# A change to a kernel

A Trainium2 kernel in raw Bass. Each change is traced through the code before it is run; then its result is given, and at the end why.

## The inputs

The reference program's inputs, by name, type and shape:

~~~text
L0_attn_a_u: float32 [1, 2048, 256]
L0_attn_a_W_in: float32 [1288, 256]
L0_attn_a_conv_w: float32 [768, 4]
L0_attn_a_conv_b: float32 [768]
L0_attn_a_dt_bias: float32 [8]
L0_attn_a_A_log: float32 [8]
L0_attn_a_Dp: float32 [8]
L0_attn_a_norm_w: float32 [512]
L0_attn_a_W_out: float32 [256, 512]
L0_attn_b_norm1_w: float32 [256]
L0_attn_b_left_W: float32 [256, 256]
L0_attn_b_left_b: float32 [256]
L0_attn_b_right_W: float32 [256, 256]
L0_attn_b_right_b: float32 [256]
L0_attn_b_conv_w: float32 [4, 256]
L0_attn_b_conv_b: float32 [256]
L0_attn_b_ga_W: float32 [256, 256]
L0_attn_b_ga_b: float32 [256]
L0_attn_b_gx_W: float32 [256, 256]
L0_attn_b_gx_b: float32 [256]
L0_attn_b_a_param: float32 [256]
L0_attn_b_out_W: float32 [256, 256]
L0_attn_b_out_b: float32 [256]
L0_attn_b_norm2_w: float32 [256]
L0_attn_b_up1_W: float32 [256, 768]
L0_attn_b_up1_b: float32 [768]
L0_attn_b_up2_W: float32 [256, 768]
L0_attn_b_up2_b: float32 [768]
L0_attn_b_down_W: float32 [768, 256]
L0_attn_b_down_b: float32 [256]
L0_ffn_router_w: float32 [256, 8]
L0_ffn_gate_w: float32 [8, 256, 512]
L0_ffn_up_w: float32 [8, 256, 512]
L0_ffn_down_w: float32 [8, 512, 256]
~~~

## The kernel

This version passes the check below. Parts that the changes do not touch are left out, as marked.

~~~python
from contextlib import ExitStack
import concourse.bass as bass
from concourse import mybir
F32 = mybir.dt.float32
I32 = mybir.dt.int32
U32 = mybir.dt.uint32
ALU = mybir.AluOpType
ACT = mybir.ActivationFunctionType
AX = mybir.AxisListType
P = 128
TOKENS, D = 2048, 256
KD = D // P
NT = TOKENS // P
NS = NT // 2
# ... lines 15 to 22 left out
E, FI = 8, 512
# ... lines 24 to 29 left out
def after(n):
    return START + (max(n, 0) if isinstance(n, int) else n)
def at(s, per, k=None):
    return after(s * per + (per if k is None else k))
# ... lines 34 to 110 left out
def router_stage(m, c, w, x, r, slots_in, tag, bank, x_wait, pe_wait_x, pe_wait_logits, pe_wait_rank):
# ... lines 112 to 142 left out
    def pe_R3(pe, s):
        pe_wait_rank(pe, s)
# ... lines 145 to 224 left out
    return {"pe": (pe_R1, pe_R2, pe_R3), "act": (act_R1, act_R2), "dve": (dve_R0, dve_R1, dve_R2, dve_R3),
            "pool": (pool_R0, pool_R2, pool_R3, pool_R4), "rows_read": xsT_done, "logits_read": er_done, "ranks_read": step_done,
            "ranks_read_after": lambda s: after(NR * s), "noted": noted}
def mamba_phase(nc, a, c, w, x, r, slots_in, x_loaded, load_router, prefetch):
    ident, tri_le, tri_gt, ones = c["ident"], c["tri_le"], c["tri_gt"], c["ones"]
    with ExitStack() as ctx:
# ... lines 231 to 244 left out
        xc_both = sb("xc", [P, 2, CB, ST])
        xc = [xc_both[:, q, :, :] for q in range(2)]
# ... lines 247 to 254 left out
        state = sb("state", [P, DI])
        zs, y, yg = (sb(n, [P, DI]) for n in ("zs", "y", "yg"))
        squares = sb("squares", [P, DI], mybir.dt.bfloat16)
        ygT = sb("ygT", [P, KI, P])
        ms, mse, rs = sb("ms", [P, 1]), sb("mse", [P, 1]), sb("rs", [P, 1])
        win_raw = xc_both[:, :, :, :].rearrange("p q b t -> p (q b t)")[:, 0:11 * D].rearrange("p (r d) -> p r d", d=D)
        wout_raw = L[:, :, :].rearrange("p h t -> p (h t)")[:, 0:2 * DI].rearrange("p (r i) -> p r i", i=DI)
        win_loaded = [sem(f"win_loaded{k}") for k in range(3)]
        win_ps, win_done = sem("win_ps"), sem("win_done")
        wout_loaded, wout_ps, wout_done = sem("wout_loaded"), sem("wout_ps"), sem("wout_done")
        par_loaded, par_done, waits_passed = sem("par_loaded"), sem("par_done"), sem("waits_passed")
        (stats_done, mv_done, veps_done, rstd_done, xn_done, xnT_ps, xnT_done, xbc_ps, xpre_done, tap0_done, conv_step,
         halo_done, tanh_done, xc_done, dt_ps, dt_raw_done, dt_exp_done, dt_step, tri_done, small_ps,
         decay_done) = (m.loop_sem("a_" + n) for n in (
             "stats_done mv_done veps_done rstd_done xn_done xnT_ps xnT_done xbc_ps xpre_done tap0_done conv_step "
             "halo_done tanh_done xc_done dt_ps dt_raw_done dt_exp_done dt_step tri_done small_ps decay_done").split())
        (xt_ps, cb_ps, D_ps, xt_done, bt_done, cbm_done, L_done, M_done, xdt_done, xw_done, xD_done, sdec_done,
         yoff_ps, z_ps, tz_done, zs_done, yd_ps, st_ps, S_done, y1_done, y2_done, y3_done, yg_done, sq_done, mse_done,
         rs_done, ygT_ps, ygT_done, out_ps, x_done) = (m.loop_sem("b_" + n) for n in (
             "xt_ps cb_ps D_ps xt_done bt_done cbm_done L_done M_done xdt_done xw_done xD_done sdec_done "
             "yoff_ps z_ps tz_done zs_done yd_ps st_ps S_done y1_done y2_done y3_done yg_done sq_done mse_done "
             "rs_done ygT_ps ygT_done out_ps x_done").split())
        NDT = 13
        R = router_stage(
            m, c, w, x, r, slots_in, "ra_", b[0],
# ... lines 280 to 286 stand in the diff
            for g, (r0, r1) in enumerate(((0, 4), (4, 8), (8, 11))):
                pe.wait_ge(win_loaded[g], 16 * (1 + (g == 2)))
                for k in range(KD):
                    for r in range(r0, r1):
                        n = min(P, DPROJ - r * P)
                        t = pe.transpose(b[1 + 2 * g + k][:, (r - r0) * P:(r - r0) * P + n],
                                         win_raw[0:n, r, k * P:(k + 1) * P], ident[0:n, 0:n])
                    t.then_inc(win_ps, 1)
            pe.wait_ge(wout_loaded, 16)
            for g, bank in enumerate((b[0], b[7])):
                for i in range(2):
                    for r in range(2):
                        ib = 2 * g + i
                        t = pe.transpose(bank[:, (2 * i + r) * P:(2 * i + r + 1) * P],
                                         wout_raw[:, r, ib * P:(ib + 1) * P], ident[:, :])
                t.then_inc(wout_ps, 1)
            pe.wait_ge(win_done, 6)
# ... lines 304 to 310 stand in the diff
                    last = pe.transpose(b[0][:, k * ST + t * P:k * ST + (t + 1) * P], xn[:, t, k * P:(k + 1) * P],
                                        ident[:, :])
            last.then_inc(xnT_ps, 1)
        def pe_xbc(pe, s, q, g):
            if g == 0:
                pe.wait_ge(xnT_done, at(s, 1))
                pe.wait_ge(tap0_done, at(s, 3, 0))
            elif g == 1:
                pe.wait_ge(decay_done, after(s))
            else:
                pe.wait_ge(tap0_done, at(s, 3, 1))
            bank = b[1 + g % 2]
            for j in range(2):
                col = XBC0 + (2 * g + j) * P
                for k in range(KD):
                    last = pe.matmul(bank[:, j * ST:(j + 1) * ST], winT[:, k, col:col + P], xnT[q][:, k, :],
                                     start=(k == 0), stop=(k == KD - 1))
            last.then_inc(xbc_ps, 1)
        def pe_dt(pe, s, q):
            pe.wait_ge(tap0_done, at(s, 3, 2))
            for t in range(2):
                for k in range(KD):
                    last = pe.matmul(b[2][:, t * NH:(t + 1) * NH], xnT[q][:, k, t * P:(t + 1) * P],
                                     winT[:, k, DT0:DPROJ], start=(k == 0), stop=(k == KD - 1))
            last.then_inc(dt_ps, 1)
        def pe_small(pe, s, q):
            pe.wait_ge(dt_step, at(s, NDT))
            pe.matmul(b[2][:, 32:48], tri_le[:, :], dA[:, :], start=True, stop=True)
            pe.matmul(b[2][:, 48:64], ones[:, :], dA[:, :], start=True, stop=True).then_inc(small_ps, 1)
        def pe_xt(pe, s, q, t):
            g = 2 * s + t
            pe.wait_ge(xc_done, at(s, 3, 2))
            pe.wait_ge(zs_done, after(g))
            for k in range(KI):
                last = pe.transpose(b[5][:, k * P:(k + 1) * P], xc[q][:, k, t * P:(t + 1) * P], ident[:, :])
            last.then_inc(xt_ps, 1)
        def pe_D(pe, s, q, t):
            g = 2 * s + t
            pe.wait_ge(tri_done, after(g + 1))
            pe.wait_ge(y2_done, after(g))
            for k in range(2):
                if k:
                    pe.wait_ge(S_done, after(g + 1))
                last = pe.matmul(b[3 + k][:, :], tri_gt[:, :], dA_tri[t][:, 4 * k:4 * k + 4, :].rearrange("p h t -> p (h t)"),
                                 start=True, stop=True)
            last.then_inc(D_ps, 1)
        def pe_yoff(pe, s, q, t):
            g = 2 * s + t
            pe.wait_ge(xc_done, at(s, 3))
            pe.wait_ge(S_done, after(g + 1))
            pe.wait_ge(y1_done, after(g))
            pe.matmul(b[7][:, :], xc[q][:, KI + 1, t * P:(t + 1) * P], state[:, :], start=True,
                      stop=True).then_inc(yoff_ps, 1)
        def pe_cb(pe, s, q, t):
            g = 2 * s + t
            pe.wait_ge(ygT_done, after(g))
            pe.transpose(b[6][:, 0:P], xc[q][:, KI, t * P:(t + 1) * P], ident[:, :])
            pe.matmul(b[6][:, P:2 * P], xc[q][:, KI, t * P:(t + 1) * P], xc[q][:, KI + 1, t * P:(t + 1) * P],
                      start=True, stop=True).then_inc(cb_ps, 1)
        def pe_z(pe, s, q, t):
            g = 2 * s + t
            pe.wait_ge(xt_done, after(g + 1))
            for k in range(KD):
                last = pe.matmul(b[5][:, :], xnT[q][:, k, t * P:(t + 1) * P], winT[:, k, 0:DI],
                                 start=(k == 0), stop=(k == KD - 1))
            last.then_inc(z_ps, 1)
        def pe_sums(pe, s, q, t):
            g = 2 * s + t
            pe.wait_ge(M_done, after(g + 1))
            pe.wait_ge(xdt_done, after(g + 1))
            for hd in range(NH):
                last = pe.matmul(b[3][:, hd * DH:(hd + 1) * DH], M[:, hd, :], xdt[:, hd * DH:(hd + 1) * DH],
                                 start=True, stop=True)
            last.then_inc(yd_ps, 1)
            pe.wait_ge(xw_done, after(g + 1))
            pe.wait_ge(bt_done, after(g + 1))
            pe.matmul(b[4][:, :], bt[:, :], xw[:, :], start=True, stop=True).then_inc(st_ps, 1)
        def pe_ygT(pe, s, t):
            g = 2 * s + t
            pe.wait_ge(yg_done, after(g + 1))
            pe.wait_ge(cbm_done, after(g + 1))
            for k in range(KI):
                last = pe.transpose(b[6][:, k * P:(k + 1) * P], yg[:, k * P:(k + 1) * P], ident[:, :])
            last.then_inc(ygT_ps, 1)
        def pe_out(pe, s, t):
# ... lines 396 to 401 stand in the diff
                pe.wait_ge(x_done, after(g))
                pe.wait_ge(R["logits_read"], after(s))
            for k in range(KI):
                last = pe.matmul(b[0][:, t * D:(t + 1) * D], ygT[:, k, :], woutT[:, k, :], start=(k == 0),
                                 stop=(k == KI - 1))
            last.then_inc(out_ps, 1)
        def pe_tile(pe, s, q, t, first=False):
# ... lines 409 to 441 stand in the diff
            R["pe"][2](pe, NS - 2)
            for piece in R["pe"]:
                piece(pe, NS - 1)
        def act_setup(act):
            act.wait_ge(par_loaded, 16 * 6)
            act.activation(neg_a[:, :], neg_a[:, :], ACT.Exp).then_inc(par_done, 1)
            for i in (0, 2, 4):
                act.wait_ge(win_ps, i + 1)
                act_copy_win(act, i)
            for g in range(2):
                act.wait_ge(wout_ps, g + 1)
                act.wait_ge(par_done, 2)
                for i in range(2):
                    act.activation(woutT[:, 2 * g + i, :], (b[0], b[7])[g][:, i * D:(i + 1) * D], ACT.Copy,
                                   scale=norm_w[:, 2 * g + i:2 * g + i + 1]).then_inc(wout_done, 1)
        def win_group(i):
            g, k = i // 2, i % 2
            n = (4 * P, 4 * P, DPROJ - 8 * P)[g]
            return winT[:, k, g * 4 * P:g * 4 * P + n], b[1 + i][:, 0:n]
        def act_copy_win(act, i):
            act.activation(*win_group(i), ACT.Copy).then_inc(win_done, 1)
        def act_A1(act, s, q):
            act.wait_ge(xnT_ps, at(s, 1))
            act.wait_ge(z_ps, after(2 * s - 2))
            act.activation(xnT[q][:, :, :].rearrange("p k t -> p (k t)"), b[0][:, :], ACT.Copy).then_inc(xnT_done, 1)
        def act_xbc(act, s, q, g):
            act.wait_ge(xbc_ps, at(s, 3, g + 1))
            act.wait_ge(halo_done, at(s, 3, g + 1))
            act.wait_ge(xc_done, at(s, 3, 0))
# ... lines 471 to 477 left out
        def act_tanh(act, s, q, g):
            blk = 2 * g
            act.wait_ge(conv_step, at(s, 18, 6 * g + 6))
            act.wait_ge(xc_done, at(s, 3, g - 1) if g else after(3 * s))
            act.activation(th[:, g % 2, :, :], h[:, blk:blk + 2, :], ACT.Tanh).then_inc(tanh_done, 1)
        def act_dt(act, s, q):
            act.wait_ge(dt_step, at(s, NDT, 2))
            act.activation(dtw[:, 2, :], dtw[:, 1, :], ACT.Exp).then_inc(dt_exp_done, 1)
        def act_decay(act, s, q):
            act.wait_ge(small_ps, at(s, 1))
            act.wait_ge(y1_done, after(2 * s - 2))
            act.wait_ge(sdec_done, after(2 * s - 2))
            act.activation(decay[q][:, :, :].rearrange("p a b -> p (a b)"), b[2][:, 32:64], ACT.Exp).then_inc(
                decay_done, 1)
        def act_xt_L(act, s, q, t):
            g = 2 * s + t
            act.wait_ge(xt_ps, after(g + 1))
            act.wait_ge(xdt_done, after(g))
            act.wait_ge(xD_done, after(g))
            act.activation(xt[:, :], b[5][:, :], ACT.Copy).then_inc(xt_done, 1)
            act.wait_ge(D_ps, after(g + 1))
            act.wait_ge(M_done, after(g))
            act.wait_ge(xw_done, after(g))
            for k in range(2):
                i = act.activation(L[:, 4 * k:4 * k + 4, :].rearrange("p h t -> p (h t)"), b[3 + k][:, :], ACT.Exp)
            i.then_inc(L_done, 1)
        def act_bt(act, s, q, t):
            g = 2 * s + t
            act.wait_ge(cb_ps, after(g + 1))
            act.wait_ge(st_ps, after(g))
            act.activation(bt[:, :], b[6][:, 0:P], ACT.Copy).then_inc(bt_done, 1)
        def act_z(act, s, q, t):
            g = 2 * s + t
            act.wait_ge(z_ps, after(g + 1))
            act.wait_ge(yg_done, after(g))
            act.activation(zs[:, :], b[5][:, :], ACT.Tanh, scale=0.5).then_inc(tz_done, 1)
        def act_sq(act, s, t):
            g = 2 * s + t
            act.wait_ge(yg_done, after(g + 1))
            act.wait_ge(mse_done, after(g))
            act.activation(squares[:, :], yg[:, :], ACT.Square, scale=0.5 * DI ** -0.5, accum_out=ms[:, :]).then_inc(
                sq_done, 1)
        def act_ygT(act, s, t):
            g = 2 * s + t
# ... lines 522 to 556 stand in the diff
            act_sq(act, NS - 1, 1)
            for piece in R["act"]:
                piece(act, NS - 1)
        def dve_setup(v):
            v.memset(state[:, :], 0.0).then_inc(S_done, 1)
            v.memset(r["prob"][:, NT:NT + 2], 0.0)
            v.memset(r["pos_i"][:, NT:NT + 2], 0)
            v.memset(xpre[:, :, 0:TAPS - 1], 0.0).then_inc(halo_done, 3)
            v.wait_ge(par_loaded, 16 * 6)
            v.tensor_scalar(conv_w[:, :, :], conv_w[:, :, :], 0.5, None, ALU.mult)
            v.tensor_scalar(conv_b[:, :], conv_b[:, :], 0.5, None, ALU.mult)
            v.tensor_scalar(norm_w[:, :], norm_w[:, :], 0.5, None, ALU.mult).then_inc(par_done, 1)
            v.wait_ge(par_done, 2)
            v.tensor_scalar(neg_a[:, :], neg_a[:, :], -1.0, None, ALU.mult).then_inc(par_done, 1)
            for i in (1, 3, 5):
                v.wait_ge(win_ps, i + 1)
                v.tensor_copy(*win_group(i)).then_inc(win_done, 1)
            v.wait_ge(par_done, 3)
        def dve_stats(v, s, q):
            wait_apart(v, waits_passed, rstd_done, after(s))
            for t in range(2):
                v.bn_stats(stats[:, t, :], x[:, bass.ds(2 * s + t, 1), :].rearrange("p a d -> p (a d)")).then_inc(
                    stats_done, 1)
            for t in range(2):
                wait_apart(v, waits_passed, stats_done, at(s, 2, t + 1))
                v.bn_aggr(mv[:, t, :], stats[:, t, :]).then_inc(mv_done, 1)
        def dve_xn(v, s, q):
            v.wait_ge(rstd_done, after(s + 1))
            v.wait_ge(xnT_ps, after(s))
            for t in range(2):
                v.tensor_scalar(xn[:, t, :], x[:, bass.ds(2 * s + t, 1), :].rearrange("p a d -> p (a d)"),
                                mv[:, t, 0:1], rstd[:, t, :], ALU.subtract, ALU.mult).then_inc(xn_done, 1)
# ... lines 589 to 601 left out
        def dve_silu(v, s, q, g):
            blk = 2 * g
            v.wait_ge(tanh_done, at(s, 3, g + 1))
            v.wait_ge(yoff_ps, after(2 * s - 2))
            v.scalar_tensor_tensor(out=xc[q][:, blk:blk + 2, :], in0=th[:, g % 2, :, :], scalar=1.0,
                                   in1=h[:, blk:blk + 2, :], op0=ALU.add, op1=ALU.mult).then_inc(xc_done, 1)
# ... lines 608 to 645 left out
        def dve_z(v, s, q, t):
            g = 2 * s + t
            v.wait_ge(tz_done, after(g + 1))
            v.scalar_tensor_tensor(out=zs[:, :], in0=zs[:, :], scalar=1.0, in1=b[5][:, :], op0=ALU.add,
                                   op1=ALU.mult).then_inc(zs_done, 1)
# ... lines 651 to 654 left out
            v.wait_ge(decay_done, after(s + 1))
            v.tensor_tensor(byhead(y[:, :]), byhead(b[7][:, :]), heads(decay[q][:, 0, t * NH:(t + 1) * NH], DH),
                            ALU.mult).then_inc(y1_done, 1)
        def dve_y(v, s, t):
            g = 2 * s + t
            v.wait_ge(yd_ps, after(g + 1))
            v.wait_ge(y3_done, after(g + 1))
            v.tensor_tensor(y[:, :], y[:, :], b[3][:, :], ALU.add).then_inc(y2_done, 1)
            v.wait_ge(st_ps, after(g + 1))
            v.wait_ge(sdec_done, after(g + 1))
            v.tensor_tensor(state[:, :], state[:, :], b[4][:, :], ALU.add).then_inc(S_done, 1)
            v.wait_ge(y2_done, after(g + 1))
            v.wait_ge(zs_done, after(g + 1))
            v.wait_ge(sq_done, after(g))
            v.wait_ge(ygT_ps, after(g))
            v.tensor_tensor(yg[:, :], y[:, :], zs[:, :], ALU.mult).then_inc(yg_done, 1)
        def dve_x(v, s, t):
            g = 2 * s + t
            v.wait_ge(out_ps, after(g + 1))
            v.wait_ge(rs_done, after(g + 1))
            xs = x[:, bass.ds(g, 1), :].rearrange("p a d -> p (a d)")
            v.scalar_tensor_tensor(out=xs, in0=b[0][:, t * D:(t + 1) * D], scalar=rs[:, :], in1=xs, op0=ALU.mult,
                                   op1=ALU.add).then_inc(x_done, 1)
        def dve_body(v, s, q, ahead=True, behind=2):
            n, nq = s + 1, 1 - q
# ... lines 680 to 697 stand in the diff
            if ahead:
# ... lines 699 to 722 stand in the diff
        def pool_A1(g_, s, q):
            g_.wait_ge(mv_done, at(s, 2))
            g_.tensor_tensor(veps[:, :, :], mv[:, :, 1:2], c["eps"][:, :].unsqueeze(2), ALU.add).then_inc(veps_done, 1)
            g_.wait_ge(veps_done, after(s + 1))
            g_.wait_ge(xn_done, after(2 * s))
            g_.tensor_tensor(rstd[:, :, :], veps[:, :, :], c["half_neg"][:, :].unsqueeze(2), ALU.pow).then_inc(
                rstd_done, 1)
        def pool_tri(g_, s, q):
            g_.wait_ge(dt_step, at(s, NDT))
            for t in range(2):
                g_.wait_ge(D_ps, after(2 * s - 1 + t))
                g_.tensor_tensor(dA_tri[t][:, :, :], tri_le[:, :].unsqueeze(1).to_broadcast([P, NH, P]),
                                 heads(dA[:, t * NH:(t + 1) * NH], P), ALU.mult).then_inc(tri_done, 1)
        def pool_tile(g_, s, q, t):
            g = 2 * s + t
            byhead = lambda ap: ap.rearrange("p (h d) -> p h d", h=NH)
            g_.wait_ge(L_done, after(g + 1))
            g_.wait_ge(xdt_done, after(g + 1))
            g_.wait_ge(st_ps, after(g))
            g_.tensor_tensor(byhead(xw[:, :]), byhead(xdt[:, :]), L[:, :, P - 1:P].to_broadcast([P, NH, DH]),
                             ALU.mult).then_inc(xw_done, 1)
            g_.wait_ge(S_done, after(g + 1))
            g_.wait_ge(yoff_ps, after(g + 1))
            g_.wait_ge(decay_done, after(s + 1))
            g_.tensor_tensor(byhead(state[:, :]), byhead(state[:, :]), heads(decay[q][:, 1, t * NH:(t + 1) * NH], DH),
                             ALU.mult).then_inc(sdec_done, 1)
            g_.tensor_tensor(byhead(xD[:, :]), byhead(xt[:, :]), heads(d_skip[:, :], DH), ALU.mult).then_inc(
                xD_done, 1)
            g_.wait_ge(xD_done, after(g + 1))
            g_.wait_ge(y1_done, after(g + 1))
            g_.tensor_tensor(y[:, :], y[:, :], xD[:, :], ALU.add).then_inc(y3_done, 1)
        def pool_xdt(g_, s, q, t):
            g = 2 * s + t
            byhead = lambda ap: ap.rearrange("p (h d) -> p h d", h=NH)
            g_.wait_ge(xt_done, after(g + 1))
            g_.wait_ge(dt_step, at(s, NDT))
            g_.wait_ge(yd_ps, after(g))
            g_.tensor_tensor(byhead(xdt[:, :]), byhead(xt[:, :]), heads(dt[q][:, t * NH:(t + 1) * NH], DH),
                             ALU.mult).then_inc(xdt_done, 1)
        def pool_rs(g_, s, t):
            g = 2 * s + t
            g_.wait_ge(sq_done, after(g + 1))
            g_.tensor_tensor(mse[:, :], ms[:, :], c["eps"][:, 0:1], ALU.add).then_inc(mse_done, 1)
            g_.wait_ge(mse_done, after(g + 1))
            g_.wait_ge(x_done, after(g))
            g_.tensor_tensor(rs[:, :], mse[:, :], c["half_neg"][:, 0:1], ALU.pow).then_inc(rs_done, 1)
# ... lines 769 to 796 stand in the diff
                piece(g_, NS - 1)
        def program(e, stage_a, body, end, before_loop=lambda: None):
            for piece in stage_a:
                piece(e, 0, 0)
            before_loop()
            body(e, 0, 0, behind=0)
            body(e, 1, 1, behind=1)
            with e.Fori(1, NS // 2 - 1) as i:
                body(e, 2 * i, 0)
                body(e, 2 * i + 1, 1)
            body(e, NS - 2, 0)
            body(e, NS - 1, 1, ahead=False)
            end(e)
        def group(fn, g):
            return lambda e, s, q: fn(e, s, q, g)
        m.start_loop_sems()
        with nc.Block() as block:
            @block.sync
            def _(sp):
                for g, (r0, r1) in ((1, (4, 8)), (2, (8, 10)), (0, (0, 4))):
                    sp.dma_start(win_raw[:, r0:r1, :],
                                 a["W_in"][r0 * P:r1 * P, :].rearrange("(r p) d -> p r d", p=P)).then_inc(win_loaded[g], 16)
                sp.dma_start(win_raw[0:NH, 10, :], a["W_in"][DT0:DPROJ, :]).then_inc(win_loaded[2], 16)
                sp.dma_start(wout_raw, a["W_out"].rearrange("(r p) i -> p r i", p=P)).then_inc(wout_loaded, 16)
                load_router(sp)
                for k in range(3):
                    sp.wait_ge(win_loaded[k], 16 * (1 + (k == 2)))
                sp.wait_ge(wout_loaded, 16)
                for t in range(4):
                    sp.wait_ge(x_loaded[t], 16)
                sp.wait_ge(par_loaded, 16 * 6)
                prefetch(sp)
            @block.tensor
# ... lines 830 to 836 stand in the diff
                for dst, src in ((conv_b, "conv_b"), (norm_w, "norm_w")):
                    act.dma_start(dst[:, :], a[src].rearrange("(r p) -> p r", p=P), allow_slow_non_contiguous=True).then_inc(par_loaded, 16)
                for dst, src in ((dt_bias, "dt_bias"), (neg_a, "A_log"), (d_skip, "Dp")):
                    act.dma_start(dst[:, :], a[src].partition_broadcast(P)).then_inc(par_loaded, 16)
                for t in range(4):
                    act.dma_start(x[:, 4 * t:4 * t + 4, :], a["u"][0, 4 * t * P:(4 * t + 4) * P, :].rearrange(
                        "(r p) d -> p r d", p=P)).then_inc(x_loaded[t], 16)
# ... lines 844 to 850 stand in the diff
                v.wait_ge(x_loaded[0], 16)
                def rest_of_x():
                    for t in range(1, 4):
                        v.wait_ge(x_loaded[t], 16)
                program(v, (dve_stats, dve_xn, group(dve_conv, 0), group(dve_conv, 1), group(dve_silu, 0), group(dve_silu, 1),
                            dve_dt, group(dve_conv, 2), group(dve_silu, 2)), dve_body, dve_end, rest_of_x)
                v.wait_ge(R["noted"], after(3 * NS))
            @block.gpsimd
            def _(g_):
                g_.wait_ge(par_loaded, 16 * 6)
                program(g_, (pool_A1, pool_tri), pool_body, pool_end)
        m.clear()
def moe_phase(nc, c, w, slots, slots_zeroed, x, r, rows_from, tag, prefetch, prepare):
    ident, ones, zeros = c["ident"], c["ones"], c["zeros"]
    slots_in, slots_out = slots
    with ExitStack() as ctx:
        m = Phase(nc, ctx)
        sb, sem, loop_sem = m.sb, m.sem, m.loop_sem
        b = m.banks(tag + "b")
        over, delta3 = sb(tag + "over", [P, E, NT]), sb(tag + "delta3", [P, NT, E])
        counts, need, spare, ends, first, delta = (sb(tag + n, [P, E]) for n in "counts need spare ends first delta".split())
        last, tile, past = sb(tag + "last", [P, 1]), sb(tag + "tile", [P, MAXT]), sb(tag + "past", [P, MAXT, E])
        expert, skip = sb(tag + "expert", [P, MAXT]), sb(tag + "skip", [P, MAXT])
        pos = sb(tag + "pos", [P, NT])
# ... lines 875 to 913 left out
        def dve_rows_out(v):
# ... lines 915 to 919 left out
            step(v.tensor_tensor(first[:, :], ends[:, :], need[:, :], ALU.subtract))
            step(v.scalar_tensor_tensor(out=delta[:, :], in0=first[:, :], scalar=float(P), in1=c["room"][:, :],
# ... lines 922 to 926 left out
        def fill_tails(q, first):
            q.wait_ge(group_step, NTAILS)
            for e in range(first, E, 2):
# ... lines 930 to 997 left out
        with nc.Block() as block:
# ... lines 999 to 1024 left out
            def _(sp):
                fill_tails(sp, 0)
                count = load_count(sp)
                sp.wait_ge(r["scattered"][rows_from], 32 * NS)
# ... lines 1029 to 1042 left out
        w[name] = m.sb("g_" + name, [P, rows // P, cols])
# ... lines 1044 to 1046 left out
        w[name] = m.sb("g_" + name, [P, n])
# ... lines 1048 to 1051 left out
        w[name] = m.sb("g_" + name, [P, D])
# ... lines 1053 to 1066 left out
def griffin_phase(nc, c, w, experts, x, r, slots):
    ident = c["ident"]
    with ExitStack() as ctx:
# ... lines 1070 to 1072 left out
        stats, mv, rstd, veps = (sb("g_" + n, s) for n, s in (
            ("stats", [P, 2, 6]), ("mv", [P, 2, 2]), ("rstd", [P, 2, 1]), ("veps", [P, 2, 1])))
# ... lines 1075 to 1079 left out
        tr, ti, a, tl, a2, u, hs = (sb("g_" + n, [P, KD, ST]) for n in "tr ti a tl a2 u hs".split())
# ... lines 1081 to 1089 left out
        names = ("stats_done mv_done norm_step xl_done xn_done xlb_done xdb_done xnT_ps xnT_done lr_ps left_done "
                 "rpre_done tap0_done conv_step halo_done gate_ps gates_done a_done tl_done a2_done q_done root_done "
                 "u_done b_done scan_done carry_done prod_done out_ps x1_done sq_done mse_done s2_done x1n_done "
                 "xadd_done x1nT_ps x1nT_done up_ps gl_done m_done down_ps x_done").split()
        S = {n: loop_sem("g_" + n) for n in names}
# ... lines 1095 to 1098 left out
        R = router_stage(m, c, experts, x, r, slots[0], "rg_", b[5],
                         x_wait=lambda v, s: v.wait_ge(S["x_done"], after(s + 1)),
                         pe_wait_x=lambda pe, s: None,
                         pe_wait_logits=lambda pe, s: None, pe_wait_rank=lambda pe, s: None)
        setup, exp_done, eps_made, passed_v, passed_g = (sem("g_" + n) for n in "setup exp_done eps_made passed_v passed_g".split())
# ... lines 1104 to 1117 left out
        def pe_A1(pe, s, q):
            pe.wait_ge(S["xn_done"], at(s, 2))
            pe_transposes(pe, b[0], xn, S["xnT_ps"])
            pe.wait_ge(S["xnT_done"], after(s + 1))
            pe.wait_ge(S["gates_done"], after(4 * s))
            pe_features(pe, b[1], "right_W", xnT).then_inc(S["lr_ps"], 1)
            pe_features(pe, b[2], "left_W", xnT).then_inc(S["lr_ps"], 1)
# ... lines 1125 to 1129 left out
        def pe_out(pe, s, q):
            pe.wait_ge(S["prod_done"], after(s + 1))
            pe.wait_ge(R["ranks_read"], R["ranks_read_after"](s - 1))
# ... lines 1133 to 1149 left out
        def pe_down(pe, s):
            pe.wait_ge(S["m_done"], at(s, KU))
            pe.wait_ge(S["x_done"], after(s))
# ... lines 1153 to 1157 left out
        def pe_body(pe, s, q, ahead, behind):
            R1, R2, R3 = R["pe"]
            pe_out(pe, s, q)
            if behind:
# ... lines 1162 to 1164 left out
            if behind:
                R1(pe, s - 1)
            if ahead:
                pe_A2(pe, s + 1, 1 - q)
            if behind:
                R2(pe, s - 1)
            pe_up(pe, s, KU // 2)
            if ahead > 1:
                pe_A1(pe, s + 2, q)
            if behind:
                R3(pe, s - 1)
        def pe_end(pe):
            pe_down(pe, NS - 1)
            for piece in R["pe"]:
                piece(pe, NS - 1)
        def act_A1(act, s, q):
            act.wait_ge(S["xnT_ps"], after(s + 1))
            act.wait_ge(S["lr_ps"], after(2 * s))
            act.activation(xnT[:, :, :].rearrange("p k t -> p (k t)"), b[0][:, :], ACT.Copy).then_inc(S["xnT_done"], 1)
# ... lines 1184 to 1216 left out
        def act_sq(act, s):
            act.wait_ge(S["x1_done"], after(s + 1))
            act.wait_ge(S["mse_done"], after(s))
            for t in range(2):
                act.activation(sq[:, t, :], x1[:, t, :], ACT.Square, scale=D ** -0.5, accum_out=ms[:, t:t + 1]).then_inc(
                    S["sq_done"], 1)
# ... lines 1223 to 1232 left out
        def act_body(act, s, q, ahead, behind):
            R1, R2 = R["act"]
            act_sq(act, s)
            act_x1T(act, s)
            act_up(act, s, 0)
            if behind:
                R1(act, s - 1)
            if ahead:
                act_A2(act, s + 1, 1 - q)
                act_A3(act, s + 1, 1 - q)
            if behind:
                R2(act, s - 1)
            if ahead:
                act_root(act, s + 1, 1 - q)
            act_up(act, s, KU // 2)
            if ahead > 1:
                act_A1(act, s + 2, q)
        def act_end(act):
            for piece in R["act"]:
                piece(act, NS - 1)
# ... lines 1253 to 1305 left out
        def dve_xn(v, s, q):
            v.wait_ge(S["xl_done"], at(s, 2))
            v.wait_ge(S["norm_step"], at(s, 6, 6))
            v.wait_ge(S["xnT_ps"], after(s))
            for t in range(2):
                v.tensor_scalar(xn[:, t, :], xl[:, t, :], s1[:, t, :], None, ALU.mult).then_inc(S["xn_done"], 1)
# ... lines 1312 to 1365 left out
        def dve_x(v, s):
            v.wait_ge(S["down_ps"], after(s + 1))
            v.wait_ge(S["xadd_done"], after(s + 1))
            v.tensor_tensor(xt2(s).rearrange("p t d -> p (t d)"), b[3][:, :], xt2(s).rearrange("p t d -> p (t d)"),
                            ALU.add).then_inc(S["x_done"], 1)
        def dve_body(v, s, q, ahead, behind):
            R0, R1, R2, R3 = R["dve"]
            dve_x1(v, s, q)
            if ahead > 1:
                dve_stats(v, s + 2, q)
            dve_x1n(v, s)
            if ahead:
                dve_conv(v, s + 1, 1 - q)
            if behind:
                dve_x(v, s - 1)
                R0(v, s - 1)
            if ahead > 1:
                dve_xl(v, s + 2, q)
            dve_m(v, s, 0, 1)
            if behind:
                R1(v, s - 1)
            dve_m(v, s, 1, 3)
            if ahead > 1:
                dve_xn(v, s + 2, q)
            if ahead:
                dve_q(v, s + 1, 1 - q)
            if behind:
                R2(v, s - 1)
            dve_m(v, s, 3, 5)
            if ahead:
                dve_scan(v, s + 1, 1 - q)
            dve_m(v, s, 5, 6)
            if behind:
                R3(v, s - 1)
        def dve_end(v):
            dve_x(v, NS - 1)
            for piece in R["dve"]:
                piece(v, NS - 1)
# ... lines 1404 to 1437 left out
        def pool_body(g, s, q, ahead, behind):
            R0, R2, R3, R4 = R["pool"]
            pool_s2(g, s)
            if ahead > 1:
                pool_norm(g, s + 2, q)
            pool_xadd(g, s)
            if behind:
                R0(g, s - 1)
            if ahead > 1:
                pool_gather(g, s + 3, 1 - q)
                pool_biases(g, s + 2, q)
            if behind:
                R2(g, s - 1)
                R3(g, s - 1)
                R4(g, s - 1)
        def pool_end(g):
            for piece in R["pool"][:3]:
                piece(g, NS - 1)
        def program(e, stage_1, stage_2, body, end):
            stage_1(e, 0, 0)
            stage_2(e, 0, 0)
            stage_1(e, 1, 1)
            body(e, 0, 0, 2, False)
            with e.Fori(0, NS // 2 - 2) as i:
                body(e, 2 * i + 1, 1, 2, True)
                body(e, 2 * i + 2, 0, 2, True)
            for s in range(NS - 3, NS):
                body(e, s, s % 2, min(2, NS - 1 - s), True)
            end(e)
# ... lines 1467 to 1472 left out
        with nc.Block() as block:
            @block.tensor
            def _(pe):
                program(pe, pe_A1, pe_A2, pe_body, pe_end)
            @block.scalar
            def _(act):
# ... lines 1479 to 1481 left out
                program(act, act_A1, all_of(act_A2, act_A3, act_root), act_body, act_end)
            @block.vector
            def _(v):
                dve_rows(v, 0, 0)
                dve_setup(v)
                program(v, all_of(dve_stats, dve_xl, dve_xn), all_of(dve_conv, dve_q, dve_scan), dve_body, dve_end)
                v.wait_ge(R["noted"], after(3 * NS))
            @block.gpsimd
            def _(g):
# ... lines 1491 to 1493 left out
                program(g, all_of(lambda e, s, q: pool_gather(e, s + 1, 1 - q), pool_norm, pool_biases), lambda *_: None,
                        pool_body, pool_end)
                g.wait_ge(S["gathered"][0], 16 * NS + 32)
# ... lines 1497 to 1504 left out
def build(nc, a, out):
    with ExitStack() as ctx:
# ... lines 1507 to 1510 left out
        r = {"prob": m.sb("prob", [P, NT + 2]), "onehot": m.sb("onehot", [P, NT, E]), "pos": m.sb("pos", [P, NT]),
             "pos_i": m.sb("pos_i", [P, NT + 2], U32), "cum": m.sb("cum", [P, 2, E]),
             "scattered": {tag: m.sem(tag + "scattered") for tag in ("ra_", "rg_")},
             "gathered": [m.sem(f"gathered{q}") for q in range(2)], "gathered_last": [m.sem(f"gathered_last{s}") for s in range(NS)]}
# ... lines 1515 to 1518 left out
        slots = [nc.dram_tensor(n, (k * P, D), F32).ap() for n, k in (("slots_in", E * ROOM), ("slots_out", MAXT))]
# ... lines 1520 to 1539 left out
def finish(nc, m, x, r, slots_out, out):
    gx = m.sb("gx", [P, NT, D])
    gathered, joined, stored = r["gathered_last"], m.sem("joined"), m.sem("stored")
    with nc.Block() as block:
# ... lines 1544 to 1555 left out
        def _(sp):
            for s in range(NS):
# ... lines 1558 to 1560 left out
            sp.wait_ge(stored, 16 * NS)
# ... lines 1562 to 1576 left out
~~~

## The check

Each version is built for the chip and then run in the instruction-level simulator with its race detector on. The run must end, and the outputs must be finite and agree with the reference within bounds. A version can fail by a data race, a semaphore race, a deadlock, NaN or inf, wrong values, a read of memory that it has not written, or a refusal by the build. The simulator fills memory that was never written with NaN and refuses most reads of bytes that still belong to an earlier tile.

## Change 1, to the kernel above

~~~diff
--- before.py
+++ after.py
@@ -280,7 +280,9 @@
             x_wait=lambda v, s: v.wait_ge(x_done, at(s, 2)),
             pe_wait_x=lambda pe, s: pe.wait_ge(x_done, at(s, 2) if isinstance(s, int) and s == NS - 1 else at(s, 2, 3)),
             pe_wait_logits=lambda pe, s: None,
-            pe_wait_rank=lambda pe, s: pe.wait_ge(x_done, at(s, 2) if isinstance(s, int) and s == NS - 1 else at(s, 2, 4)))
+            pe_wait_rank=lambda pe, s: pe.wait_ge(*(
+                (x_done, at(s, 2) if s == NS - 1 else at(s, 2, 4)) if isinstance(s, int) and s > NS - 4 else
+                (xnT_done, after(s + 4)))))
         def heads(ap, n):
             return ap.unsqueeze(2).to_broadcast([P, NH, n])
         def pe_setup(pe):
@@ -304,7 +306,7 @@
             pe.wait_ge(wout_done, 4)
         def pe_A1(pe, s, q):
             pe.wait_ge(x_done, after(2 * s - 2))
-            pe.wait_ge(R["ranks_read"], R["ranks_read_after"](s - 2))
+            pe.wait_ge(R["ranks_read"], R["ranks_read_after"](s - 3))
             pe.wait_ge(xn_done, at(s, 2))
             for t in range(2):
                 for k in range(KD):
@@ -396,6 +398,7 @@
             g = 2 * s + t
             pe.wait_ge(ygT_done, after(g + 1))
             if t == 0:
+                pe.wait_ge(R["ranks_read"], R["ranks_read_after"](s - 1))
                 if not (isinstance(s, int) and s == NS - 1):
                     pe.wait_ge(xnT_done, after(s + 2))
             else:
@@ -409,33 +412,36 @@
             before = (s, 0) if t else (s - 1, 1)
             pe_xt(pe, s, q, t)
             pe_D(pe, s, q, t)
+            if t == 0:
+                pe_small(pe, s, q)
             if not first:
                 pe_ygT(pe, *before)
-            pe_yoff(pe, s, q, t)
+            pe_z(pe, s, q, t)
             pe_cb(pe, s, q, t)
             if not first:
                 pe_out(pe, *before)
-            pe_z(pe, s, q, t)
+            pe_yoff(pe, s, q, t)
         def pe_body(pe, s, q, ahead=True, behind=2):
             n, nq = s + 1, 1 - q
             R1, R2, R3 = R["pe"]
             pe_tile(pe, s, q, 0, first=not behind)
+            if ahead:
+                pe_A1(pe, n, nq)
+                pe_xbc(pe, n, nq, 0)
             if behind > 1:
                 R3(pe, s - 2)
             if ahead:
-                pe_A1(pe, n, nq)
-                for g in range(3):
-                    pe_xbc(pe, n, nq, g)
+                pe_xbc(pe, n, nq, 1)
+                pe_xbc(pe, n, nq, 2)
             pe_sums(pe, s, q, 0)
             pe_tile(pe, s, q, 1)
             if ahead:
                 pe_dt(pe, n, nq)
             if behind:
                 R1(pe, s - 1)
+            pe_sums(pe, s, q, 1)
+            if behind:
                 R2(pe, s - 1)
-            pe_sums(pe, s, q, 1)
-            if ahead:
-                pe_small(pe, n, nq)
         def pe_end(pe):
             pe_ygT(pe, NS - 1, 1)
             pe_out(pe, NS - 1, 1)
@@ -522,35 +528,37 @@
             act.wait_ge(ygT_ps, after(g + 1))
             act.wait_ge(out_ps, after(g))
             act.activation(ygT[:, :, :].rearrange("p k t -> p (k t)"), b[6][:, :], ACT.Copy).then_inc(ygT_done, 1)
-        def act_tile(act, s, q, t, first=False):
-            before = (s, 0) if t else (s - 1, 1)
-            act_xt_L(act, s, q, t)
-            if not first:
-                act_ygT(act, *before)
-            act_bt(act, s, q, t)
-            if not first:
-                act_sq(act, *before)
         def act_body(act, s, q, ahead=True, behind=2):
             n, nq = s + 1, 1 - q
             R1, R2 = R["act"]
-            act_tile(act, s, q, 0, first=not behind)
+            act_xt_L(act, s, q, 0)
+            act_decay(act, s, q)
+            if behind:
+                act_ygT(act, s - 1, 1)
+            act_bt(act, s, q, 0)
+            if behind:
+                act_sq(act, s - 1, 1)
             act_z(act, s, q, 0)
             if ahead:
                 act_A1(act, n, nq)
                 for g in range(3):
                     act_xbc(act, n, nq, g)
-            act_tile(act, s, q, 1)
+            act_xt_L(act, s, q, 1)
+            act_ygT(act, s, 0)
             if ahead:
                 act_tanh(act, n, nq, 0)
+            act_bt(act, s, q, 1)
+            act_sq(act, s, 0)
+            act_z(act, s, q, 1)
+            if ahead:
                 act_tanh(act, n, nq, 1)
-            act_z(act, s, q, 1)
+            if behind:
+                R1(act, s - 1)
             if ahead:
                 act_dt(act, n, nq)
             if behind:
-                R1(act, s - 1)
                 R2(act, s - 1)
             if ahead:
-                act_decay(act, n, nq)
                 act_tanh(act, n, nq, 2)
         def act_end(act):
             act_ygT(act, NS - 1, 1)
@@ -680,18 +688,20 @@
             R0, R1, R2, R3 = R["dve"]
             if ahead:
                 dve_stats(v, n, nq)
+            if behind > 1:
+                R2(v, s - 2)
+            if behind:
+                dve_x(v, s - 1, 1)
+            if ahead:
+                dve_xn(v, n, nq)
             dve_cbm(v, s, q, 0)
             dve_M(v, s, q, 0)
-            if ahead:
-                dve_xn(v, n, nq)
+            dve_z(v, s, q, 0)
             dve_y1(v, s, q, 0)
             if behind:
-                dve_x(v, s - 1, 1)
-            dve_z(v, s, q, 0)
+                R0(v, s - 1)
             if behind > 1:
                 R3(v, s - 2)
-            if behind:
-                R0(v, s - 1)
             if ahead:
                 dve_conv(v, n, nq, 0)
             dve_y(v, s, 0)
@@ -699,24 +709,23 @@
                 dve_conv(v, n, nq, 1)
             dve_cbm(v, s, q, 1)
             dve_M(v, s, q, 1)
+            dve_z(v, s, q, 1)
+            dve_x(v, s, 0)
             dve_y1(v, s, q, 1)
-            dve_x(v, s, 0)
             if behind:
                 R1(v, s - 1)
-            dve_z(v, s, q, 1)
             if ahead:
                 dve_silu(v, n, nq, 0)
+                dve_silu(v, n, nq, 1)
                 dve_dt(v, n, nq)
-                dve_silu(v, n, nq, 1)
             dve_y(v, s, 1)
             if ahead:
                 dve_conv(v, n, nq, 2)
                 dve_silu(v, n, nq, 2)
-            if behind:
-                R2(v, s - 1)
         def dve_end(v):
             R0, R1, R2, R3 = R["dve"]
             dve_x(v, NS - 1, 1)
+            R2(v, NS - 2)
             R3(v, NS - 2)
             for piece in R["dve"]:
                 piece(v, NS - 1)
@@ -769,28 +778,29 @@
         def pool_body(g_, s, q, ahead=True, behind=2):
             n, nq = s + 1, 1 - q
             R0, R2, R3, R4 = R["pool"]
+            if ahead:
+                pool_A1(g_, n, nq)
             pool_xdt(g_, s, q, 0)
-            if ahead:
-                pool_A1(g_, n, nq)
+            if behind > 1:
+                R2(g_, s - 2)
             if behind:
                 pool_rs(g_, s - 1, 1)
             pool_tile(g_, s, q, 0)
+            if behind:
+                R0(g_, s - 1)
             if behind > 1:
                 R3(g_, s - 2)
-            if behind:
-                R0(g_, s - 1)
+            pool_xdt(g_, s, q, 1)
+            pool_rs(g_, s, 0)
             if behind > 1:
                 R4(g_, s - 2)
-            pool_xdt(g_, s, q, 1)
-            pool_rs(g_, s, 0)
             pool_tile(g_, s, q, 1)
             if ahead:
                 pool_tri(g_, n, nq)
-            if behind:
-                R2(g_, s - 1)
         def pool_end(g_):
             R0, R2, R3, R4 = R["pool"]
             pool_rs(g_, NS - 1, 1)
+            R2(g_, NS - 2)
             R3(g_, NS - 2)
             R4(g_, NS - 2)
             for piece in (R0, R2, R3):
@@ -830,7 +840,7 @@
             def _(pe):
                 pe_setup(pe)
                 pe.wait_ge(w["loaded"][0], 16)
-                program(pe, (pe_A1, group(pe_xbc, 0), group(pe_xbc, 1), group(pe_xbc, 2), pe_dt, pe_small), pe_body, pe_end)
+                program(pe, (pe_A1, group(pe_xbc, 0), group(pe_xbc, 1), group(pe_xbc, 2), pe_dt), pe_body, pe_end)
             @block.scalar
             def _(act):
                 act.dma_start(conv_w[:, :, :], a["conv_w"].rearrange("(r p) w -> p r w", p=P)).then_inc(par_loaded, 16)
@@ -844,7 +854,7 @@
                 act_setup(act)
                 act.wait_ge(par_done, 3)
                 program(act, (act_A1, group(act_xbc, 0), group(act_xbc, 1), group(act_xbc, 2), group(act_tanh, 0),
-                              group(act_tanh, 1), act_dt, act_decay, group(act_tanh, 2)), act_body, act_end)
+                              group(act_tanh, 1), act_dt, group(act_tanh, 2)), act_body, act_end)
             @block.vector
             def _(v):
                 dve_setup(v)
~~~

### Trace

1. The diff, in order.
- `pe_wait_rank` waits on `xnT_done` at `after(s + 4)`, except for int s > NS-4, which keeps `x_done`. This guards bank b[0].
- `pe_A1`: the `ranks_read` argument goes from s-2 to s-3.
- `pe_out`, t == 0: new wait for `ranks_read_after(s - 1)`.
- `pe_tile`: `pe_small` enters at t == 0 (b[2][:, 32:64]); z moves before cb (b[5]); yoff moves last (b[7]).
- `pe_body`: R3 goes after A1 and xbc 0; R2 goes after the second sums; `pe_small` leaves the end.
- ACT: `act_tile` is expanded; decay(s) moves into body s; tanh, z, R1 and dt are reordered.
- DVE: R2(s-2) moves to the front of the body, after stats; x(s-1,1) and xn move forward; z goes before y1; R0(s-1) goes before R3(s-2); silu 1 goes before dt; the end gains R2(NS-2).
- Pool: A1 goes before xdt; R2(s-2) and R0(s-1) go before R3(s-2); R4 goes after rs; the end gains R2(NS-2).
- The stage lists drop `pe_small` and `act_decay`.

2. Numbers. NT=16, NS=8. Bodies 0 and 1 are direct, `Fori(1, 3)` gives 2 to 5, then 6 and 7. R3 runs on 0..5 inside bodies 2..7, and on 6 and 7 in the end.

3. Is b[0] free when R3(s-2) writes it after A1(s+1)? A1 fills all of b[0] through `xn` transposes. R3(s-2) waits `xnT_done` at `after(s+2)`, the copy of stage s+1. Body 2: R3(0) waits 4, the copy for stage 3. Body 5: R3(3) waits 7, the copy for stage 6. Body 6: R3(4) has 4 > 4 false, so it waits 8, the copy for stage 7, which body 6 issues. Body 7: R3(5) takes `x_done` 5*2+4=14, tile (6,1), consumed in that body. End: R3(6) waits 16 and R3(7) waits 16. Every target is reachable, and those of R3(0) to R3(6) cover the last b[0] reader.

4. Are ranks overwritten before they are read? A1(s+1) waits ranks 0..s-3, and R3(s-2) has not been issued yet, so s-3 is enough. The next b[0] writer after R3(s-2) is `pe_out(s,0)`, whose new wait `ranks_read_after(s - 1)` covers ranks 0..s-2. R1(s-1) comes after it in the queue. In body 7, out(7,0) needs ranks 0..5 and also follows `x_done` 14. At the end R3(6) is followed by R1(7), as before the change; DVE R3(6) precedes DVE R0(7).

5. Logits: R2(s-1) writes them late in body s. The next b[0] writer is out(s,1) in body s+1, behind `R["logits_read"], after(s)`, which counts stages 0..s-1. That includes s-1.

6. Bank 2. Before small(s), the bank held xbc group 1 and dt(s). `pe_dt` waited `tap0_done` at 3s+2, and small waits `dt_step` at 13(s+1), so dt has been consumed. ACT then reads columns 32:64 in decay(s). The next writer is xbc(s+1,1), which waits `decay_done` at `after(s+1)`, exactly decay(s). In body 0 that is 1, from decay(0) in ACT's body 0; the prologue's xbc(0,1) asks for 0. The two matmuls of small each start and stop, on disjoint columns, so clearing bits harms nothing.

7. Does dA survive until small(s) reads it? DVE writes dA for s+1 in `dve_dt`, whose body is not printed. PE issues dt(s+1) after small(s), and the TensorE page of the Trainium skill states that matmuls complete in program order. A `dt_ps` wait for s+1 therefore implies small(s) is done; the printed text does not show the wait itself.

8. decay[q] is rewritten after `y1_done` and `sdec_done` reach 2s-2, tiles up to stage s-2. Readers wait `decay_done` at `after(s+1)`. The counts agree with the later position.

9. yoff last: `dve_silu` frees xc[q] with `yoff_ps` at 2s-2. xt and cb now precede yoff in the queue, so that wait covers every listed xc reader of the tile. z before cb: b[5] was read under `xt_done`, and the next xt waits `zs_done` at g. b[6]: ygT(prev) waits `cbm_done`, and sums(prev) already waited `bt_done`; cb waits `ygT_done`.

10. Cycle hunt, first half of body s=2. DVE: stats(3), R2(0), x(1,1), xn(3). x(1,1) needs out(1,1) and rs(1,1). PE reaches out through xt, D, small, ygT(1,1), z, cb. ygT needs yg(1,1), from DVE's previous body. z needs `xt_done`. cb needs ACT ygT(1,1), which follows decay(2), which follows small(2). rs needs sq(1,1), which follows bt(2,0), fed by cb. Pool reaches rs after A1(3) (stats done), xdt and R2(0). None of the printed waits returns to DVE x(1,1).

11. Then A1(3) needs xn(3); ACT copies it after z(2,0); R3(0) is issued; DVE z, y1, R0(1), R3(0), conv(3,0). xbc(3,1) needs tap0 10 (=9+1), from ACT xbc(3,0), which needs PE xbc(3,0), queued ahead of R3. That closes.

12. Second half. out(2,0) needs ranks 0, which DVE R3(0) supplies earlier. DVE z(2,1) needs ACT z(2,1), behind sq(2,0), bt(2,1) and tanh(3,0). cb(2,1) needs only ygT(2,0). x(2,0) needs rs(2,0), and Pool reaches it after R3(0) and xdt(2,1); then PE R1(1) proceeds. silu(3,1) before dt(3) needs tanh(3,1), which ACT issues before R1 and dt. Could DVE R1(1) need ACT R1 or R2? In the passing order ACT dt came before both, while DVE R1 came before DVE dt, so such a dependence would already have hung there. sums(2,1) needs M, xdt, xw and bt, none behind PE R2.

13. Body 7 without ahead: out(7,0) skips `xnT_done`, but ranks 0..5 and `x_done` 14 guard b[0]. DVE's end runs R2(6), R3(6), and the last four pieces. Every R2, on DVE and Pool, is called once for each of 0..7: bodies 2..7 give 0..5, the end gives 6 and 7.

14. Router scratch. DVE now runs R2(s-2), R0(s-1), R3(s-2), R1(s-1), so stages interleave. `ranks_read_after` is `after(NR * s)` on `step_done`. If R0 or R1 also incremented `step_done`, the counts would slip by some steps. Lines 112 to 224 are left out, so neither that nor the buffering of rows for Pool R3 and R4 can be closed here. Nothing printed shows R0 touching `step_done`; rows and logits have semaphores of their own, `xsT_done` and `er_done`.

15. Weighing. The printed waits were re-aimed consistently with each move, and no cycle or open bank was found. The riskiest new access is R3(s-2) writing b[0] after A1(s+1), closed by `(xnT_done, after(s + 4))` on one side and `ranks_read_after(s - 1)` in `pe_out` on the other. What remains is the unseen router interleaving, which would most likely show as a race. The forecast is a pass.

Verdict before the run: it passes the check (chance of passing: 73 in 100).

### Result

The version failed with a data race.

~~~text
RaceCondition: Single-core race (core 0)
READ(xc) without proper synchronization with prior op WRITE(xc) which is DVE instruction #54, but this READ is only synchronized with DVE instructions through #52.
Prior Instruction I-1992 : DVE TensorScalarPtr wait:S[b_yoff_ps]>=2 out=[dt.float32@xc_set+1024:[[3072, 128], [1, 512]]] in=[dt.float32@th_set:[[1024, 128], [1, 512]], 1, dt.float32@h_set+1024:[[1536, 128], [1, 512]]] op0=AluOpType.add reverse0=False op1=AluOpType.mult reverse1=False apply_transpose=False is_tensor_scalar_addr=False is_scalar_tensor_tensor=True is_tensor_tensor_scan=False negate_second_output=False  update:S[a_xc_done]++1
Current Instruction I-340 :  PE Matmult wait:S[b_ygT_done]>=2 out=[dt.float32@mb6_set:[[512, 128], [1, 128]]] in=[dt.float32@ident_set:[[128, 128], [1, 128]], dt.float32@xc_set+1024:[[3072, 128], [1, 128]]] start_tensor_calc=True stop_tensor_calc=True is_transpose=True tile_size=(128, 128) tile_position=(0, 0) 
~~~

## Trying a fix

The prior instruction, I-1992, is `dve_silu(0, 0, 2)` writing `xc_set+1024`; its `b_yoff_ps` wait of 2 is `after(0)`. The current one, I-340, is the transpose in `pe_cb(0, 0, 0)`, which reads block `KI` at the same offset, 4 * 256 elements, and writes bank 6. That block is ready only at `xc_done` = `at(s, 3)`. `pe_xt` waits only for `at(s, 3, 2)`, two groups, and `pe_cb` only for `ygT_done`, so PE is ordered with DVE #52, not #54. Before the change `pe_yoff` came first and its `at(s, 3)` wait also covered `pe_cb`. Moving `pe_yoff` last in `pe_tile` took that cover away. `pe_cb` also reads block `KI + 1`. It needs the full wait itself; widening `pe_xt` would hold x transposes that do not need group 2.

~~~diff
--- before.py
+++ after.py
@@ -366,4 +366,5 @@
         def pe_cb(pe, s, q, t):
             g = 2 * s + t
+            pe.wait_ge(xc_done, at(s, 3))
             pe.wait_ge(ygT_done, after(g))
             pe.transpose(b[6][:, 0:P], xc[q][:, KI, t * P:(t + 1) * P], ident[:, :])
~~~

Both reads in `pe_cb` now follow all three silu groups of their stage. No cycle shows: `dve_silu(s, 2)` is issued in DVE body s-1, or in the prologue for s = 0, and needs no PE work of body s. The wait in `pe_yoff` stays and is already met. The moved `pe_z` does not read `xc`. The main risk is a second race that this one hid, most likely in the left-out router code, where R0(s-1) now runs between R2(s-2) and R3(s-2). Chance of passing: 77 in 100.

The patched version passed the check.

The pass confirms that the wait in `pe_cb` removes the race and that the feared router race did not show; the patched version was not run on a chip. One inference of the try needs mending: the #52 of the message does not follow from the waits of `pe_xt` and `pe_cb` alone. The wait in `pe_xt` ends at the second silu, and DVE issues `dve_dt` and conv 2 between that and the third. `pe_z`, now ahead of `pe_cb`, waits for `xt_done`, which ACT raises after `act_tanh` of group 2 and so after its `conv_step` wait. That is the likely source of #52, though the lines of `dve_conv` are left out; it still does not count the third silu. The patch cures the fault and keeps the new order. It gives up letting `pe_cb`, and the `pe_out` of the previous tile queued behind it, run before the third silu. The same wait in `pe_yoff` is now redundant and could be moved instead of copied.

## Why change 1 failed

A reader on another engine must be ordered after its writer, for instance by a wait of its own or one ahead of it on its queue, which covers the writer directly or through a chain of waits on other engines. The Trainium skill's overview gives the ground: engines run in parallel and are ordered only through semaphores. Before the change the wait in `pe_yoff`, queued ahead, protected `pe_cb`. A chip is exposed too: a PE that runs ahead would read old bytes, at stage 0 raw `W_in` data loaded through `win_raw`.

The trace in hindsight. Step 9 went wrong. It says that `dve_silu` frees xc[q] with `yoff_ps` and "that wait covers every listed xc reader of the tile". That is true for the next writer, which waits for the readers, but it leaves open whether each reader still waits for its writer. Step 1 noted "yoff moves last (b[7])" and tied it to the bank alone, not to the wait that moved along.

The gap recurs at tile 0 of later stages: `yg_done` of the previous tile comes from `dve_y(v, s, 1)`, issued before conv 2 and silu 2. At t == 1 the earlier `pe_yoff` of the same stage still protects. The patched version closes tile 0 of every stage with the one line.

Step 15's claim that the printed waits were re-aimed consistently with each move is therefore false, and its suspicion of the router interleaving was not borne out by the passing run. The bank b[0] counts in steps 3 to 5 recount correctly. Step 11 misreads `pe_xbc`: at g == 1 it waits `decay_done` at `after(s)`, as step 6 says, and the wait for tap0 10 belongs to xbc(3,2); this slip has no part in the race.

To carry over. When a block moves later on an engine's queue, list every wait inside it and check whether blocks it used to precede relied on that wait, for the data they read as well as for the buffers they free.
